# A change to a kernel

A Trainium2 kernel in Tile. Each change is traced through the code before it is run; then its result is given, and at the end why.

## The kernel

This version passes the check below. Parts that the changes do not touch are left out, as marked.

~~~python
from contextlib import ExitStack
import concourse.bass as bass
import concourse.tile as tile
from concourse import mybir
from concourse.masks import make_identity
from concourse._compat import with_exitstack
F32 = mybir.dt.float32
F16 = mybir.dt.float16
BF16 = mybir.dt.bfloat16
I32 = mybir.dt.int32
AF = mybir.ActivationFunctionType
ALU = mybir.AluOpType
AX = mybir.AxisListType
ET = mybir.EngineType
PSUM = bass.MemoryType.PSUM
DRAM = bass.MemoryType.DRAM
SX = 2.0 ** 11
SNUM = 2.0 ** -25
ONE = 2.0 ** 10
CAP = 6
SURE = 3
WQB = 2
GA = 4
GB = 2
TB2 = 2
TA = 2
PREP_GAP = 9
MAN = 0
LR = 80
NORM_ACT = (0, 1)
NPE = 32
LX = 8
AHEAD = 4
RB = 6
YB = 1
LOS = 2
LAG = (8, 20)
PK = 1
PL = 2
ND = 4
NE = 6
SHARE = 1.3
EPS_LN = 1e-5
EPS_DEN = 1e-6
BIG = 1.5 * 2.0 ** 30
PRODUCTS = ((0, 0), (0, 1), (1, 0))
@with_exitstack
def kernel_body(
    ctx: ExitStack,
    tc: tile.TileContext,
    x: bass.AP,
# ... lines 52 to 61 left out
):
    nc = tc.nc
    B, T, D = x.shape
    E, _, FF = w1.shape
    P = 128
    N = B * T
    NT = N // P
    TB = T // P
    KD = D // P
    KF = FF // P
    NP = D // 32
    BLK = 2 * P
    NJ = E * CAP
    xf = x.rearrange("b t d -> (b t) d")
    of = out.rearrange("b t d -> (b t) d")
    cp = ctx.enter_context(tc.tile_pool(name="const", bufs=1))
    dp = ctx.enter_context(tc.tile_pool(name="dram", bufs=1, space=DRAM))
    ps = ctx.enter_context(tc.tile_pool(name="ps", bufs=1, space=PSUM))
    def psum(name, dt=F32, tag="R"):
        return ps.tile([P, 512 if dt == F32 else 1024], dt, tag=tag, name=name, bufs={"R": RB, "Y": YB, "S": 1}[tag])
    xres = cp.tile([P, NT, D], F32, name="xres")
    def load_x(t0, t1):
        nc.sync.dma_start(xres[:, t0:t1, :], xf[t0 * P : t1 * P, :].rearrange("(t p) d -> p t d", p=P))
    idh = cp.tile([P, P], F16, name="idh")
    ones = cp.tile([P, P], F32, name="ones")
    nc.vector.memset(ones, 1.0)
    cmask = cp.tile([P, NP, 64], BF16, name="cmask")
    nc.vector.memset(cmask, SNUM)
    for h in range(2):
        nc.gpsimd.affine_select(
            cmask[64 * h : 64 * h + 64], cmask[64 * h : 64 * h + 64],
            [[0, NP], [1, 64]], ALU.is_ge, 0.0, base=0, channel_multiplier=-1,
        )
    smask = cp.tile([P, 2, NP, 17], BF16, name="smask")
    nc.vector.memset(smask, SNUM)
    nc.gpsimd.affine_select(
        smask, smask, [[0, 2], [-16, NP], [0, 17]], ALU.is_ge, 0.0, base=0, channel_multiplier=1
    )
    nc.gpsimd.affine_select(
        smask, smask, [[0, 2], [16, NP], [0, 17]], ALU.is_ge, 0.0, base=15, channel_multiplier=-1
    )
    mhalf = cp.tile([P, 8], F32, name="mhalf")
    nc.vector.memset(mhalf, -0.5)
    wqk = [cp.tile([P, KD, 3, 2, P], F16, name=f"wqkv{h}") for h in range(2)]
    wpj = [cp.tile([P, 2, D], F16, name=f"wpj{h}") for h in range(2)]
    wga = [cp.tile([P, KD, E], F16, name=f"wga{h}") for h in range(2)]
    scl = cp.tile([P, 8], F32, name="scl")
    cqk = cp.tile([P, 2], F32, name="cqk")
    sqk = cp.tile([P, 2], F32, name="sqk")
    cpj = cp.tile([P, 1], F32, name="cpj")
    cga = cp.tile([P, 1], F32, name="cga")
    epsd = cp.tile([P, 1], F32, name="epsd")
    gbt = cp.tile([P, E], F32, name="gbt")
    def pow2_root(p, v, tmp):
        nc.vector.tensor_scalar(tmp, v.bitcast(I32), 24, None, ALU.logical_shift_right)
        nc.vector.tensor_scalar(tmp, tmp, -1, 189, ALU.mult, ALU.add)
        nc.vector.tensor_scalar(p.bitcast(I32), tmp, 23, None, ALU.logical_shift_left)
    def weights_gen():
        wi = ep
        wall = wp.tile([P, WC], F32, name="wall", tag="wq", bufs=WQB).rearrange("p (c d) -> p c d", d=D)
        wr, wpr = wall[:, 0:6, :], wall[:, 6:8, :]
        load_x(0, 1)
        nc.sync.dma_start(wr[:, 0:4, :], w_attn[0 : 2 * D, :].rearrange("(c p) i -> p c i", p=P))
        load_x(1, 2)
        load_x(2, 4)
        nc.sync.dma_start(wr[:, 4:6, :], w_attn[2 * D :, :].rearrange("(c p) i -> p c i", p=P))
        nc.sync.dma_start(wpr, w_proj.rearrange("(c p) i -> p c i", p=P))
        for t in range(4, NT, 4):
            load_x(t, t + 4)
        rn = wi.tile([P, 9], F32, name="rn")
# ... lines 132 to 139 left out
        gb1 = wi.tile([P, E], F32, name="gb1")
        nc.gpsimd.dma_start(gb1, gate_b.rearrange("(o e) -> o e", o=1).to_broadcast((P, E)))
        nc.gpsimd.dma_start(gbt, expert_bias.rearrange("(o e) -> o e", o=1).to_broadcast((P, E)))
        yield
        for c in range(8):
            if c in (0, 1, 2, 3, 6):
                nc.scalar.activation(junk, wall[:, c, :], AF.Square, accum_out=rn[:, c : c + 1])
            else:
                nc.vector.scalar_tensor_tensor(
                    junkp, wall[:, c, :], 1.0, wall[:, c, :], ALU.mult, ALU.mult, accum_out=rn[:, c : c + 1]
# ... lines 150 to 152 left out
        rm = wi.tile([P, 5], F32, name="rm")
# ... lines 154 to 158 left out
        rd = wi.tile([5, 6], F32, name="rd")
        nc.vector.tensor_reduce(rd[:, 5:6], pr[:5, :P], AX.X, ALU.max)
        nc.vector.tensor_scalar(rd[:, 0:5], idf[:5, :5], rd[:, 5:6], None, ALU.mult)
        nc.tensor.matmul(pr[:, P : P + 5], ones[:5, :], rd[:, 0:5], start=True, stop=True)
        ra = wi.tile([P, 8], F32, name="ra")
        nc.vector.memset(ra[:, 7:8], 1.0)
        nc.vector.tensor_scalar(ra[:, 0:5], pr[:, P : P + 5], 0.5, 1e-30, ALU.mult, ALU.add)
        nc.vector.tensor_scalar(ra[:, 5:7], ra[:, 0:2], 512.0, 1.0, ALU.mult, ALU.add)
        pw = wi.tile([P, 8], F32, name="pw")
        pow2_root(pw, ra, wi.tile([P, 8], I32, name="pwi"))
        nc.vector.tensor_scalar(scl[:, 0:5], pw[:, 0:5], 2.0 ** 15, None, ALU.mult)
        yield
        def split(pt, shp, hi, lo, col):
            nc.scalar.activation(hi, shp(pt), AF.Copy, scale=scl[:, col : col + 1])
            for o in range(2):
                nc.vector.scalar_tensor_tensor(
                    lo[:, o], shp(pt)[:, o], scl[:, col : col + 1], hi[:, o], ALU.mult, ALU.subtract
                )
        for t3 in range(3):
            for k in range(KD):
# ... lines 179 to 181 left out
                split(
                    pt,
                    lambda a: a.rearrange("i (p o d) -> i o p d", o=2, d=16),
                    wqk[0][:, k, t3].rearrange("i o (p d) -> i o p d", d=16),
                    wqk[1][:, k, t3].rearrange("i o (p d) -> i o p d", d=16),
# ... lines 187 to 189 left out
            if t3 == 0:
                ci = wi.tile([P, 5], F32, name="ciw")
# ... lines 192 to 203 left out
        wg = wi.tile([P, KD * E], F32, name="wsg")
        nc.vector.tensor_scalar(wg, pt, scl[:, 4:5], None, ALU.mult)
        nc.vector.tensor_copy(wga[0].rearrange("p k e -> p (k e)"), wg)
        nc.vector.tensor_tensor(
            wga[1].rearrange("p k e -> p (k e)"), wg, wga[0].rearrange("p k e -> p (k e)"), ALU.subtract
        )
        yield
# ... lines 211 to 225 left out
    def on(t, f, *a):
        if 0 <= t < NT:
            f(t, *a)
    NR = 8
    xT = cp.tile([P, NR, 2 * KD, P], F16, name="xT")
    xn_d = dp.tile([N, 2 * D], F16, name="xn_d")
    lns = {}
    GROUPS = ((0, 2), (2, 4), (4, 8), (8, 16), (16, 24), (24, 32))
    group_of = {t: g for g, (a, b) in enumerate(GROUPS) for t in range(a, b)}
    def ln_stats(t):
# ... lines 236 to 238 left out
        if j == 0:
            lns[g] = dict(
                mv=lp.tile([P, n, 2], F32, name=f"mv{g}"), ve=lp.tile([P, n], F32, name=f"ve{g}"),
                rs=lp.tile([P, n], F32, name=f"rs{g}"),
            )
        d = lns[g]
        st = lp.tile([P, 6], F32, name="st", bufs=4)
        nc.vector.bn_stats(st, xres[:, t, :])
        nc.vector.bn_aggr(d["mv"][:, j, :], st)
        if t == b - 1:
            nc.vector.tensor_scalar(d["ve"], d["mv"][:, :, 1], EPS_LN, None, ALU.add)
            nc.gpsimd.tensor_tensor(d["rs"], d["ve"], mhalf[:, :n], ALU.pow)
    def ln_rstd(g):
        d = lns[g]
        q0 = lp.tile([P, 8], F32, name="q0", bufs=2)[:, : d["rs"].shape[1]]
        nc.vector.tensor_tensor(q0, d["rs"], d["rs"], ALU.mult)
        nc.vector.tensor_tensor(q0, q0, d["ve"], ALU.mult)
        nc.vector.tensor_scalar(q0, q0, -0.5 * SX, 1.5 * SX, ALU.mult, ALU.add)
        nc.vector.tensor_tensor(d["rs"], d["rs"], q0, ALU.mult)
    def ln_norm(t):
        d, j = lns[group_of[t]], t - GROUPS[group_of[t]][0]
        xs = lp.tile([P, D], F32, name="xs", bufs=3)
        nc.vector.tensor_scalar(xs, xres[:, t, :], d["mv"][:, j, 0:1], d["rs"][:, j : j + 1], ALU.subtract, ALU.mult)
        if t % 2 == 0:
            lns["xh", t // 2] = lp.tile([P, 2, 2, D], F16, name="xh", bufs=2)
        xh = lns["xh", t // 2][:, t % 2]
        nc.scalar.copy(xh[:, 0, :], xs)
        lns["xs", t] = xs
    def ln_lo(t):
        xs, xh = lns.pop(("xs", t)), lns["xh", t // 2]
        nc.gpsimd.tensor_tensor(xh[:, t % 2, 1, :], xs, xh[:, t % 2, 0, :], ALU.subtract)
        if t % 2 == 1:
            rows = slice((t - 1) * P, (t + 1) * P)
            nc.sync.dma_start(
                xn_d[rows, :].rearrange("(p t) d -> p (t d)", p=P), xh.rearrange("p t h d -> p (t h d)")
            )
    def ln_tr(t):
        xh = lns["xh", t // 2]
        if t % 2 == 0:
            lns["xT", t // 2] = (
                xT[:, t : t + 2] if t < NR else lp.tile([P, 2, 2 * KD, P], F16, name="xts", bufs=2)
# ... lines 280 to 288 left out
    def load_xT(t):
        r = t % NR
        nc.sync.dma_start_transpose(
            xT[:, r : r + 2].rearrange("p t c r -> p (t c) r"),
            xn_d[t * P : (t + 2) * P, :].rearrange("(p t) d -> p (t d)", p=P),
        )
    def gate_tiles(g):
        lg = psum(f"lg{g}")[:, : 2 * E].rearrange("p (t e) -> p t e", e=E)
        xt = lns.pop(("xT", g))
        for t in range(2):
            i = 0
            for hx, hw in PRODUCTS:
                for k in range(KD):
                    nc.tensor.matmul(lg[:, t, :], xt[:, t, 2 * hx + k, :], wga[hw][:, k, :], start=(i == 0), stop=(i == 5))
                    i += 1
        nc.vector.scalar_tensor_tensor(
            lgs[:, :, 2 * g : 2 * g + 2].rearrange("p e t -> p t e"), lg, cga, gbt.unsqueeze(1).to_broadcast((P, 2, E)), ALU.mult, ALU.add
        )
    gidx = cp.tile([P, NJ], I32, name="gidx")
    sidx = cp.tile([P, NJ], I32, name="sidx")
    cnt = cp.tile([P, E], I32, name="cnt")
    cntf = cp.tile([P, E], F32, name="cntf")
    fm = cp.tile([P, NT], F32, name="fm")
    rank = cp.tile([P, NT], F32, name="rank")
    RGROUPS = ((0, 12), (12, 24), (24, 32))
    rt = {}
    def iota(rp, name, shape, pattern, base=0, mult=0, dt=F32):
        t = rp.tile([P] + shape, dt, name=name)
        nc.gpsimd.iota(t, pattern, base=base, channel_multiplier=mult, allow_small_or_imprecise_dtypes=True)
        return t
    def route_setup(rp):
# ... lines 320 to 328 left out
        for i, (a, b) in enumerate(RGROUPS):
            later = rp.tile([P, E, b - a], F32, name=f"later{i}")
# ... lines 331 to 333 left out
    def route_group(rp, g):
# ... lines 335 to 337 left out
        def tmp(name, dt=F32):
            return rp.tile([P, RGROUPS[0][1]], dt, name=name)[:, :n]
# ... lines 340 to 343 left out
        eq = rp.tile([P, E, RGROUPS[0][1]], F32, name="eq")[:, :, :n]
# ... lines 345 to 348 left out
        oh = rp.tile([P, E * n], F16, name=f"oh{g}")
# ... lines 350 to 354 left out
        for _ in range(0 if last else LAG[0]):
# ... lines 356 to 359 left out
        cum = rp.tile([P, E * n], F32, name=f"cum{g}")
# ... lines 361 to 368 left out
        cur = rp.tile([P, E * n], F32, name=f"cur{g}")
# ... lines 370 to 382 left out
        CH = 4
# ... lines 384 to 399 left out
        for _ in range(0 if last else LAG[1]):
# ... lines 401 to 409 left out
        if not last:
            rt["pf"] = rp.tile([P, 2 * NJ], F16, name="pf")
# ... lines 412 to 414 left out
        pa = rp.tile([P, NJ], F32, name="pa")
# ... lines 416 to 420 left out
    def route_end(rp):
        pl = rt["place"].rearrange("p (e i) -> p e i", e=E)
        nc.vector.tensor_tensor(pl, pl, cntf.unsqueeze(2).to_broadcast((P, E, CAP)), ALU.is_ge)
        gf = rp.tile([P, NJ], F32, name="gf")
        nc.vector.tensor_copy(gf, gidx)
        nc.vector.scalar_tensor_tensor(sidx, rt["place"], 2.0 * N, gf, ALU.mult, ALU.add)
    WC = KD * FF
    WQ = WC // 2
    WA = WC + KF
    WB = WC + 1 + D
    wp = ctx.enter_context(tc.tile_pool(name="wts", bufs=1))
    wts = [[wp.tile([P, n], F32, name=f"w{m}_{i}") for m, n in enumerate((WA, WB))] for i in range(2)]
    b1t = wp.tile([P, E + 1, KF], F32, name="b1t")
    nsq = wp.tile([P, E + 1, 8], F32, name="nsq")
    prep = {}
    def bias_load():
        b1r = wts[1][0][: KF * E, :P]
        nc.scalar.dma_start(b1r, b1.rearrange("e (c f) -> (e c) f", f=P))
        return b1r
    def bias_tr(b1r):
        nc.vector.memset(nsq, 0.0)
        pb = psum("pb")[:, : E * KF]
        nc.tensor.transpose(pb, b1r, idf[: KF * E, : KF * E])
        nc.vector.tensor_copy(b1t[:, :E, :].rearrange("p e c -> p (e c)"), pb)
    def halves(e, m):
        wt = wts[e % 2][m]
        ws = wt[:, :WC].bitcast(F16)
        return ws[:, :WC], ws[:, WC:], wt[:, WC:]
    def expert_load(e, m):
        wq = wp.tile([P, WC], F32, name="wq", bufs=WQB)
        if m == 0:
            nc.sync.dma_start(wq.rearrange("p (k f) -> p k f", k=KD), w1[e].rearrange("(k p) f -> p k f", p=P))
        else:
            nc.sync.dma_start(wq.rearrange("p (k d) -> p k d", k=KF), w2[e].rearrange("(k p) d -> p k d", p=P))
        prep["wq", m] = wq
    def expert_norm(e, m, i):
        hi, _, _ = halves(e, m)
        if m == 0 and i == 0:
            nc.scalar.activation(hi[:, :KF], b1t[:, e, :], AF.Square, scale=0.125, accum_out=nsq[:, e, 4:5])
        q = prep["wq", m][:, i * WQ : (i + 1) * WQ]
        acc = nsq[:, e, 2 * m + i : 2 * m + i + 1]
        if m in NORM_ACT or e == 0:
            nc.scalar.activation(hi[:, :WQ], q, AF.Square, accum_out=acc)
        else:
            nc.vector.scalar_tensor_tensor(hi[:, :WQ], q, 1.0, q, ALU.mult, ALU.mult, accum_out=acc)
    def expert_total(e):
        n2 = nsq[:, e, 0:4].rearrange("p (m i) -> p m i", i=2)
        nc.vector.tensor_tensor(nsq[:, e, 4:5], nsq[:, e, 4:5], nsq[:, e, 0:1], ALU.add)
        nc.vector.tensor_copy(nsq[:, e, 5:6], nsq[:, e, 2:3])
        nc.vector.tensor_tensor(nsq[:, e, 4:6], nsq[:, e, 4:6], n2[:, :, 1], ALU.add)
        pn = psum(f"pn{e}")[:, 0:2]
        nc.tensor.matmul(pn, ones, nsq[:, e, 4:6], start=True, stop=True)
        prep["pn"] = pn
    def expert_scale(e):
        prep["sc"] = sc = wp.tile([P, 10], F32, name="sce", bufs=2)
        nc.vector.tensor_scalar(sc[:, 6:8], prep.pop("pn"), 0.5, 1e-30, ALU.mult, ALU.add)
        pow2_root(sc[:, 0:2], sc[:, 6:8], sc[:, 8:10].bitcast(I32))
        nc.vector.tensor_scalar(sc[:, 2:4], sc[:, 0:2], 2.0 ** 14, None, ALU.mult)
        nc.vector.tensor_scalar(halves(e, 0)[2][:, :KF], b1t[:, e, :], sc[:, 0:1], 2.0 ** 10, ALU.mult, ALU.mult)
        nc.vector.scalar_tensor_tensor(sc[:, 4:5], sc[:, 0:1], 2.0 ** 24, sc[:, 1:2], ALU.mult, ALU.mult)
        nc.vector.reciprocal(halves(e, 1)[2][:, 0:1], sc[:, 4:5])
    def expert_hi(e, m, i):
        hi, _, _ = halves(e, m)
        q = slice(i * WQ, (i + 1) * WQ)
        nc.scalar.activation(hi[:, q], prep["wq", m][:, q], AF.Copy, scale=prep["sc"][:, 2 + m : 3 + m])
    def expert_lo(e, m, i):
        hi, lo, _ = halves(e, m)
        q = slice(i * WQ, (i + 1) * WQ)
        for h in range(LOS):
            q = slice(i * WQ + h * (WQ // LOS), i * WQ + (h + 1) * (WQ // LOS))
            nc.vector.scalar_tensor_tensor(
                lo[:, q], prep["wq", m][:, q], prep["sc"][:, 2 + m : 3 + m], hi[:, q], ALU.mult, ALU.subtract
            )
    def prep_gen(e):
        if e >= E:
            return
        for m in range(2):
            for i in range(2):
                expert_norm(e, m, i)
                yield
        for _ in range(PREP_GAP):
            yield
        expert_total(e)
        nc.sync.dma_start(halves(e, 1)[2][:, 1 : 1 + D], b2[e : e + 1, :].to_broadcast((P, D)))
        yield
        yield
        expert_scale(e)
        last = None
        for m in range(2):
            for i in range(2):
                expert_hi(e, m, i)
                if last:
                    expert_lo(e, *last)
                last = (m, i)
                yield
        expert_lo(e, *last)
        if e + 1 < E:
            expert_load(e + 1, 0)
            expert_load(e + 1, 1)
        yield
    actx = ctx.enter_context(ExitStack())
    fp = actx.enter_context(tc.tile_pool(name="attf", bufs=2))
    hp = actx.enter_context(tc.tile_pool(name="atth", bufs=2))
    yp = actx.enter_context(tc.tile_pool(name="atty", bufs=2))
    one = actx.enter_context(tc.tile_pool(name="atto", bufs=1))
    NST = 2
    qst = [one.tile([96, NP, BLK], F16, name=f"qst{i}") for i in range(NST)]
    kst = [one.tile([96, 2, NP, BLK], F16, name=f"kst{i}") for i in range(NST)]
    NV = 4
    vfs = [[one.tile([P, 2 * 2 * NP * 17], F16, name=f"v{i}_{h}") for h in range(2)] for i in range(NV)]
    vts = [[v.rearrange("p (o q e) -> p o q e", o=2, e=17) for v in vs] for vs in vfs]
    def clear_gen():
        for i in range(NV):
            nc.gpsimd.memset(vfs[i][0].bitcast(F32), 0.0)
            nc.gpsimd.memset(vfs[i][1].bitcast(F32), 0.0)
            nc.gpsimd.memset(vts[i][0][0:64, 0, :, 16:17], ONE)
            nc.gpsimd.memset(vts[i][0][64:128, 1, :, 16:17], ONE)
            yield
            if i < NST:
                nc.gpsimd.memset(kst[i].bitcast(F32), 0.0)
                yield
    ectx = ctx.enter_context(ExitStack())
    ep = lp = ectx.enter_context(tc.tile_pool(name="early", bufs=1))
    lgs = ep.tile([P, E, NT], F32, name="lgs")
    idf = ep.tile([P, P], F32, name="idf")
    make_identity(nc, idf)
    nc.vector.tensor_copy(idh, idf)
    onesh = ep.tile([P, P], F16, name="onesh")
    nc.vector.memset(onesh, 1.0)
    trih = ep.tile([P, P], F16, name="trih")
    nc.vector.memset(trih, -1.0)
    nc.gpsimd.affine_select(trih, trih, [[-1, P]], ALU.is_ge, 0.0, base=0, channel_multiplier=1)
    SW = 2 * NP * 17
    SH = NP * 17
    dds, exs, hls, kts, ahs, snap, pys, yhs, yTs, pSs, scs, sfs, pvs, yfs = {}, {}, {}, {}, {}, {}, {}, {}, {}, {}, {}, {}, {}, {}
    def qk_pe(g, t3):
        if t3 == 0:
            hls[g] = hp.tile([P, 2, 2, 2, BLK], F16, name="hl", bufs=4)
        r = 2 * g % NR
        pq = psum(f"pq{g}_{t3}").rearrange("p (o t) -> p o t", o=2)
        for o in range(2):
            i = 0
            for hw, hx in PRODUCTS:
                for k in range(KD):
                    nc.tensor.matmul(
                        pq[:, o, :].rearrange("p (a t) -> p a t", t=P), wqk[hw][:, k, t3, o, :], xT[:, r : r + 2, 2 * hx + k, :],
                        start=(i == 0), stop=(i == 5),
                    )
                    i += 1
        col = slice(t3, t3 + 1)
        ex = fp.tile([P, 2, BLK], F32, name="ex")
        nc.scalar.activation(ex, pq, AF.Exp, scale=cqk[:, col])
        x1 = fp.tile([P, 2, BLK], F32, name="x1")
        nc.scalar.activation(x1, pq, AF.Identity, scale=cqk[:, col], bias=1.0)
        exs[g, t3] = (ex, x1)
    def qk_phi(g, t3):
        ex, x1 = exs[g, t3]
        nc.vector.scalar_tensor_tensor(ex, ex, 1.0, x1, ALU.min, ALU.max)
        nc.scalar.activation(hls[g][:, 0, :, t3, :], ex, AF.Copy, scale=sqk[:, t3 : t3 + 1])
    def qk_lo(g, t3):
        ex, _ = exs.pop((g, t3))
        hl = hls[g]
        nc.vector.scalar_tensor_tensor(
            hl[:, 1, :, t3, :], ex, sqk[:, t3 : t3 + 1], hl[:, 0, :, t3, :], ALU.mult, ALU.subtract
        )
        dd = dp.tile([2, 2, P, BLK], F16, name=f"qk_d{t3}", bufs=3)
        nc.sync.dma_start(dd.rearrange("h o r t -> r h o t"), hl[:, :, :, t3, :])
        dds[g, t3] = dd
    def stack_in(g, t3):
        dd = dds.pop((g, t3))
        dst = qst[g % NST] if t3 == 0 else kst[g % NST]
        for o in range(2):
            for j in range(3):
                rw = slice(48 * o + 16 * j, 48 * o + 16 * j + 16)
                h = ((0, 0, 1), (0, 1, 0))[t3][j]
                nc.sync.dma_start(
                    dst[rw] if t3 == 0 else dst[rw, o], dd[h, o].rearrange("(p d) t -> d p t", d=16)
                )
    def v_pe(t):
        vt = vts[t % NV]
        pv = psum(f"pv{t}")[:, : 2 * P].rearrange("p (c f) -> p c f", c=2)
        for c in range(2):
            cs = slice(64 * c, 64 * c + 64)
            for o in range(2):
                i = 0
                for hx, hw in PRODUCTS:
                    for k in range(KD):
                        nc.tensor.matmul(
                            pv[64 * o : 64 * o + 64, c, :], xT[:, t % NR, 2 * hx + k, cs], wqk[hw][:, k, 2, o, :],
                            start=(i == 0), stop=(i == 5),
                        )
                        i += 1
        pvs[t] = []
        for o in range(2):
            rw = slice(64 * o, 64 * o + 64)
            pvo = pv[rw].rearrange("p c (q e) -> p (c q) e", e=16)
            nc.scalar.mul(vt[0][rw, o, :, 0:16], pvo, 2.0 ** -15)
            pvs[t].append(pvo)
    def v_lo(t):
        vt = vts[t % NV]
        for o, pvo in enumerate(pvs.pop(t)):
            rw = slice(64 * o, 64 * o + 64)
            nc.vector.scalar_tensor_tensor(
                vt[1][rw, o, :, 0:16], pvo, 2.0 ** -15, vt[0][rw, o, :, 0:16], ALU.mult, ALU.subtract
            )
    def ktr_part(t):
        hl, tl = hls[t // 2], t % 2
        pk = psum(f"pk{t}", F16)[:, : 4 * P].rearrange("p (h c f) -> p h c f", h=2, c=2)
        for h in range(2):
            for c in range(2):
                for o in range(2):
                    nc.tensor.transpose(
                        pk[64 * o : 64 * o + 64, h, c, :],
                        hl[:, h, o, 1, tl * P + 64 * c : tl * P + 64 * c + 64], idh,
                    )
        kts[t] = yp.tile([P, 2, 2, P], F16, name="kt", bufs=3)
        nc.scalar.copy(kts[t], pk)
    def score_part(t, c):
        g, tl = t // 2, t % 2
        qs, ks = qst[g % NST], kst[g % NST]
        lt = slice(tl * P + 64 * c, tl * P + 64 * c + 64)
        pc = psum(f"pc{t}_{c}").rearrange("p (q t) -> p q t", q=NP)
        for q in range(NP):
            for o in range(2):
                nc.tensor.matmul(pc[64 * o : 64 * o + 64, q, :], ks[:, o, q, lt], qs[:, q, lt], start=True, stop=True)
        sc = fp.tile([P, NP, 64], F32, name="sc", bufs=2)
        nc.vector.tensor_tensor(sc, pc, cmask, ALU.mult)
        scs[t, c] = sc
    def score_split(t, c):
        sc = scs.pop((t, c))
        ah = hp.tile([P, NP, 64], F16, name="ah", bufs=4)
        al = hp.tile([P, NP, 64], F16, name="al", bufs=4)
        nc.scalar.copy(ah, sc)
        nc.gpsimd.tensor_tensor(al, sc, ah, ALU.subtract)
        ahs[t, c] = (ah, al)
    def state_part(t, c):
        ch = 2 * (t % TB) + c
        if ch == 2 * TB - 1:
            return
        if ch == 0:
            pSs[0] = psum(f"pS{t}", tag="S")[:, :SW]
        pS, kt, vt = pSs[0], kts[t], vts[t % NV]
        for i, (hk, hv) in enumerate(PRODUCTS):
            nc.tensor.matmul(
                pS.rearrange("p (o f) -> p o f", o=2), kt[:, hk, c, :],
                vt[hv][:, :, c * NP : (c + 1) * NP, :].rearrange("p o q e -> p o (q e)"),
                start=(ch == 0 and i == 0), stop=(i == 2), skip_group_check=(ch > 0),
            )
        sf = yp.tile([P, SW], F32, name="sf")
        nc.vector.tensor_tensor(sf, pS, smask.rearrange("p o q e -> p (o q e)"), ALU.mult)
        sfs[t, c] = sf
    def state_split(t, c):
        if (t, c) not in sfs:
            return
        sf = sfs.pop((t, c))
        sh = [yp.tile([P, SW], F16, name=f"sh{h}", bufs=4) for h in range(2)]
        nc.scalar.copy(sh[0], sf)
        nc.gpsimd.tensor_tensor(sh[1], sf, sh[0], ALU.subtract)
        snap[t, c] = sh
    def y_part(t, c):
# ... lines 681 to 684 left out
        py, hl, vt = pys[t], hls[g], vts[t % NV]
        lt = slice(tl * P + 64 * c, tl * P + 64 * c + 64)
        rw = slice(64 * c, 64 * c + 64)
        first = True
        if ch > 0:
            sh = snap.pop((t, 0) if c == 1 else (t - 1, 1))
            for o in range(2):
                for hq, hs in PRODUCTS:
# ... lines 693 to 696 left out
                    first = False
        aa = ahs.pop((t, c))
        for q in range(NP):
            for i, (ha, hv) in enumerate(PRODUCTS):
                nc.tensor.matmul(
                    py[rw, :, q, :], aa[ha][:, q, :], vt[hv][:, :, c * NP + q, :],
                    start=first, stop=(q == NP - 1 and i == 2),
                )
                first = False
        if c == 0:
            return
        pyf = pys.pop(t).rearrange("p o q e -> p (o q) e")
        dn = yp.tile([P, 2 * NP], F32, name="dn")
        nc.vector.tensor_scalar(dn, pyf[:, :, 16], epsd, 1.0 / ONE, ALU.add, ALU.mult)
        nc.vector.reciprocal(dn, dn)
        yf = yp.tile([P, 2 * NP, 16], F32, name="yf")
        nc.vector.tensor_tensor(yf, pyf[:, :, 0:16], dn.unsqueeze(2).to_broadcast((P, 2 * NP, 16)), ALU.mult)
        yh = yp.tile([P, 2, D], F16, name="yh")
        yff = yf.rearrange("p q e -> p (q e)")
        nc.gpsimd.tensor_scalar(yh[:, 0, :], yff, 1.0, 0.0, ALU.mult, ALU.add)
        yhs[t] = (yh, yff)
    def y_lo(t):
        yh, yff = yhs[t]
        nc.vector.tensor_tensor(yh[:, 1, :], yff, yh[:, 0, :], ALU.subtract)
    def ytr_part(t):
        yh, _ = yhs.pop(t)
        pt = psum(f"pyt{t}", F16)[:, : 4 * P].rearrange("p (c t) -> p c t", c=4)
        for c in range(4):
            nc.tensor.transpose(pt[:, c, :], yh[:, c // 2, (c % 2) * P : (c % 2 + 1) * P], idh)
        yTs[t] = yp.tile([P, 4, P], F16, name="yT")
        nc.scalar.copy(yTs[t], pt)
    def proj_part(t):
        yT = yTs.pop(t)
        po = psum(f"po{t}")[:, :D]
        i = 0
        for hy, hw in PRODUCTS:
            for o in range(2):
                nc.tensor.matmul(po, yT[:, 2 * hy + o, :], wpj[hw][:, o, :], start=(i == 0), stop=(i == 5))
                i += 1
        nc.vector.scalar_tensor_tensor(xres[:, t, :], po, cpj, xres[:, t, :], ALU.mult, ALU.add)
    def take(gen, n):
        for _ in range(n):
            if next(gen, "done") == "done":
                return False
        return True
    yt_d = dp.tile([N, D], F32, name="yt_d")
    NYO = 3
    scatters = []
    slot = {}
    def gather_tile(j, rows=None):
        if j % 2 == 0:
            slot[j // 2, "xg"] = tp.tile([P, 2, 2 * D], F16, name="xg", bufs=GB)
        nc.gpsimd.indirect_dma_start(
            out=slot[j // 2, "xg"][:, j % 2, :], out_offset=None, in_=xn_d[:, :],
            in_offset=bass.IndirectOffsetOnAxis(ap=gidx[:, j : j + 1] if rows is None else rows, axis=0),
        )
    def transpose_tiles(j, n=2):
        xg = slot.pop((j // 2, "xg"))
        xgt = tp.tile([P, 2, 4, P], F16, name="xgt", bufs=TB2)
        nc.sync.dma_start_transpose(
            xgt[:, :n].rearrange("p t c r -> p (t c) r"), xg[:, :n, :].rearrange("p t d -> p (t d)")
        )
        for i in range(n):
            slot[j + i, "xT"] = xgt[:, i]
    def w1_part(j, p):
        xgt = slot[j, "xT"]
        hi, lo, bs = halves(j // CAP, 0)
        w = [h.rearrange("p (k f) -> p k f", k=KD) for h in (hi, lo)]
        ph = psum(f"ph{j}_{p}")[:, : 2 * P].rearrange("p (c t) -> p c t", c=2)
        for c in range(2):
            fs = slice((2 * p + c) * P, (2 * p + c + 1) * P)
            i = 0
            for hw, hx in PRODUCTS:
                for k in range(KD):
                    nc.tensor.matmul(ph[:, c, :], w[hw][:, k, fs], xgt[:, 2 * hx + k, :], start=(i == 0), stop=(i == 5))
                    i += 1
        hf = tp.tile([P, 2, P], F32, name="hf", bufs=2)
        for c in range(2):
            nc.scalar.activation(
                hf[:, c, :], ph[:, c, :], AF.Relu, bias=bs[:, 2 * p + c : 2 * p + c + 1], scale=2.0 ** -15
            )
        slot[j, "hf", p] = hf
    def h_split(j, p):
        hf = slot.pop((j, "hf", p))
        if p == 0:
            slot[j, "hs"] = [tp.tile([P, KF, P], F16, name=f"hs{h}", bufs=2) for h in range(2)]
        hs = slot[j, "hs"]
        cs = slice(2 * p, 2 * p + 2)
        nc.vector.tensor_copy(hs[0][:, cs, :], hf)
        nc.vector.tensor_tensor(hs[1][:, cs, :], hf, hs[0][:, cs, :], ALU.subtract)
    def w2_part(j, p):
        hi, lo, extra = halves(j // CAP, 1)
        w = [h.rearrange("p (k d) -> p k d", k=KF) for h in (hi, lo)]
        hs = slot[j, "hs"]
        if p == 0:
            slot[j, "py"] = psum(f"pye{j}")[:, :D]
        py = slot[j, "py"]
        for c in (2 * p, 2 * p + 1):
            for i, (hh, hw) in enumerate(PRODUCTS):
                nc.tensor.matmul(
                    py, hs[hh][:, c, :], w[hw][:, c, :], start=(c == 0 and i == 0), stop=(c == KF - 1 and i == 2)
                )
        if p == KF // 2 - 1:
            slot.pop((j, "py"))
            slot.pop((j, "hs"))
            slot.pop((j, "xT"))
            nc.vector.scalar_tensor_tensor(yos[j % NYO], py, extra[:, 0:1], extra[:, 1 : 1 + D], ALU.mult, ALU.add)
    def scatter_tile(j):
        ins = nc.gpsimd.indirect_dma_start(
            out=yt_d[:, :], out_offset=bass.IndirectOffsetOnAxis(ap=sidx[:, j : j + 1], axis=0), in_=yos[j % NYO],
            in_offset=None, bounds_check=N - 1, oob_is_err=False,
        )
        for s in scatters:
            tc.declare_no_dep(ins.ins, s.ins, reason="the slots scatter to distinct rows")
        scatters.append(ins)
    NW = KF // 2
    def slot_items(j):
        def first():
            if j + GA < NJ:
                gather_tile(j + GA)
            if j % 2 == 0 and j + TA < NJ:
                transpose_tiles(j + TA)
        def w1(p):
            w1_part(j, p)
            if p > 0:
                h_split(j, p - 1)
        def w2(p):
            if p == 0:
                h_split(j, NW - 1)
            w2_part(j, p)
        def w1_w2():
            for p in range(NW):
                w1(p)
            for p in range(NW):
                w2(p)
        e, i = j // CAP, j % CAP
        if i == 0:
            slot["ne"] = nc.values_load(
                cnt[0:1, e : e + 1], engines=(ET.PE, ET.Activation, ET.DVE), min_val=0, max_val=N
            )
        yield 0.3, first
        if i < SURE:
            for p in range(NW):
                yield 0.65, lambda: w1(p)
            for p in range(NW):
                yield 0.65, lambda: w2(p)
        else:
            def arm():
                with tc.If(slot["ne"] > i * P):
                    w1_w2()
            yield (4.5, 2.5, 1.5)[i - SURE], arm
        yield 0, lambda: scatter_tile(j)
    def overflow():
        NO = NT - CAP
        tab_d = dp.tile([NO * P, 1], I32, name="tab_d")
        ovx_d = dp.tile([NO, 1], I32, name="ovx_d")
        b1_d = dp.tile([E, P, KF], F32, name="b1_d")
        mi = wp.tile([P, 2], I32, name="mi")
        mf = wp.tile([P, 1], F32, name="mf")
        nc.vector.tensor_reduce(mf, cntf, AX.X, ALU.max)
        nc.vector.tensor_copy(mi[:, 0:1], mf)
        most = nc.values_load(mi[0:1, 0:1], min_val=0, max_val=N)
        with tc.If(most > CAP * P):
            xw = wp.tile([P, WC], F32, name="xw", tag="wq", bufs=WQB)
            at = [0]
            def tmp(n, dt=F32):
                t = xw[:, at[0] : at[0] + n]
                at[0] += n
                return t if dt == F32 else t.bitcast(dt)
            oi = tmp(E, I32)
            ns, inc, exc, one1 = tmp(E), tmp(E), tmp(E), tmp(E)
            nc.vector.tensor_scalar(ns, cntf, float(-CAP * P), 0.0, ALU.add, ALU.max)
            nc.vector.tensor_scalar(oi, ns, P - 1.0, None, ALU.add)
            nc.vector.tensor_scalar(oi, oi, 7, None, ALU.logical_shift_right)
# ... lines 871 to 873 left out
            nc.vector.tensor_tensor(exc, inc, ns, ALU.subtract)
            pos, hit = tmp(NT), tmp(NT)
            posi, tok = tmp(NT, I32), tmp(NT, I32)
            nc.vector.tensor_scalar(hit, rank, CAP * P - 0.5, float(2 * N), ALU.is_lt, ALU.mult)
            nc.vector.scalar_tensor_tensor(pos, rank, float(-CAP * P), hit, ALU.add, ALU.add)
            for e in range(E):
                nc.vector.tensor_scalar(hit, fm, float(E - e), exc[:, e : e + 1], ALU.is_equal, ALU.mult)
                nc.vector.scalar_tensor_tensor(pos, hit, float(P), pos, ALU.mult, ALU.add)
            nc.vector.tensor_copy(posi, pos)
            nc.gpsimd.iota(tok, [[2 * P, NT // 2], [1, 2]], base=0, channel_multiplier=2)
            none, kk, xe, xh = tmp(NO, I32), tmp(NO), tmp(NO), tmp(NO)
            nc.gpsimd.iota(none, [[0, NO]], base=N, channel_multiplier=0)
            nc.sync.dma_start(tab_d.rearrange("(k p) o -> p (k o)", p=P), none)
            nc.gpsimd.iota(kk, [[1, NO]], base=0, channel_multiplier=0, allow_small_or_imprecise_dtypes=True)
            nc.vector.memset(xe, 0.0)
            for e in range(E - 1):
# ... lines 890 to 892 left out
            nc.vector.tensor_copy(xi, xe)
            nc.sync.dma_start(ovx_d.rearrange("k o -> o k"), xi[0:1, :])
            nc.sync.dma_start(b1_d.rearrange("e p c -> p e c"), b1t[:, :E, :])
            for t in range(NT):
                nc.gpsimd.indirect_dma_start(
                    out=tab_d[:, :], out_offset=bass.IndirectOffsetOnAxis(ap=posi[:, t : t + 1], axis=0),
                    in_=tok[:, t : t + 1], in_offset=None, bounds_check=NO * P - 1, oob_is_err=False,
                )
            ids = wp.tile([P, 2], I32, name="ids")
            with tc.For_i(0, NO, 1) as k:
                nc.sync.dma_start(mi[0:1, 1:2], ovx_d[bass.ds(k, 1), :])
                ex = nc.values_load(mi[0:1, 1:2], engines=(ET.SP,), min_val=0, max_val=E - 1)
                nc.sync.dma_start(ids[:, 0:1], tab_d[bass.ds(k * P, P), :])
                nc.vector.tensor_scalar(ids[:, 1:2], ids[:, 0:1], N - 1, None, ALU.min)
                nc.sync.dma_start(b1t[:, E, :], b1_d[bass.ds(ex, 1)].rearrange("e p c -> p (e c)"))
                nc.sync.dma_start(halves(E, 1)[2][:, 1 : 1 + D], b2[bass.ds(ex, 1), :].to_broadcast((P, D)))
                nc.vector.memset(nsq[:, E, :], 0.0)
                for m in range(2):
                    wq = wp.tile([P, WC], F32, name="wqx", tag="wq", bufs=WQB)
                    if m == 0:
                        nc.sync.dma_start(
                            wq.rearrange("p (k f) -> p k f", k=KD),
                            w1[bass.ds(ex, 1)].rearrange("e (k p) f -> p (e k) f", p=P),
                        )
                    else:
                        nc.sync.dma_start(
                            wq.rearrange("p (k d) -> p k d", k=KF),
                            w2[bass.ds(ex, 1)].rearrange("e (k p) d -> p (e k) d", p=P),
                        )
                    prep["wq", m] = wq
                    for i in range(2):
                        expert_norm(E, m, i)
                expert_total(E)
                expert_scale(E)
                for m in range(2):
                    for i in range(2):
                        expert_hi(E, m, i)
                        expert_lo(E, m, i)
                j = E * CAP
                gather_tile(j, ids[:, 1:2])
                transpose_tiles(j, 1)
                for p in range(NW):
                    w1_part(j, p)
                    h_split(j, p)
                for p in range(NW):
                    w2_part(j, p)
                nc.gpsimd.indirect_dma_start(
                    out=yt_d[:, :], out_offset=bass.IndirectOffsetOnAxis(ap=ids[:, 0:1], axis=0), in_=yos[j % NYO],
                    in_offset=None, bounds_check=N - 1, oob_is_err=False,
                )
    def attn_items(n):
        qg, qt = (n + 5) // 2, (n + 5) % 2
        has_q = qg < NT // 2
        yield 0.4, lambda: on(n + 1, score_part, 0)
        yield 0.9, lambda: on(n + 2, v_pe)
        yield 0.3, lambda: on(n + 2, ktr_part)
        if n + LX >= NR and (n + LX) % 2 == 0:
            yield 0, lambda: on(n + LX, load_xT)
        yield 0, lambda: on(n + 1, score_split, 0)
        yield 0.3, lambda: on(n - 1, ytr_part)
        yield 0, lambda: on(n + 2, v_lo)
        yield 0.7, lambda: on(n, y_part, 0)
        yield 0.3, lambda: on(n + 1, state_part, 0)
        if has_q:
            yield 1.3, lambda: qk_pe(qg, qt)
        yield 0, lambda: on(n + 1, state_split, 0)
        yield 0.6, lambda: on(n - 1, proj_part)
        yield 0.4, lambda: on(n + 1, score_part, 1)
        if has_q:
            yield 0, lambda: qk_phi(qg, qt)
        yield 0.7, lambda: on(n, y_part, 1)
        yield 0, lambda: on(n + 1, score_split, 1)
        if 0 <= n + 4 < NT:
            yield 0, lambda: stack_in((n + 4) // 2, (n + 4) % 2)
        yield 0.3, lambda: on(n + 1, state_part, 1)
        if has_q:
            yield 0, lambda: qk_lo(qg, qt)
        yield 0, lambda: on(n, y_lo)
        yield 0, lambda: on(n + 1, state_split, 1)
    def mix(a, b, share):
        ca = cb = 0.0
        for cost, f in a:
            f()
            ca += cost
            while cb < share * ca:
                got = next(b, None)
                if got is None:
                    break
                got[1]()
                cb += got[0]
    def ln_ticks(p0):
        stats = 2 * p0
        for k in range(p0, NT // 2 + 3):
            while stats < min(NT, 2 * (k + AHEAD)):
                ln_stats(stats)
                stats += 1
            if 2 * k < NT:
                g = group_of[2 * k]
                if GROUPS[g][0] == 2 * k:
                    ln_rstd(g)
                ln_norm(2 * k)
                yield
                ln_norm(2 * k + 1)
                yield
                ln_lo(2 * k)
                ln_lo(2 * k + 1)
                yield
            on(2 * k - 2, ln_tr)
            on(2 * k - 1, ln_tr)
            yield
            g = k - 2
            if 0 <= g < NT // 2:
                gate_tiles(g)
                lns["gated"] = 2 * g + 2
                yield
    def route_gen():
        for i, (_, b) in enumerate(RGROUPS):
            while lns.get("gated", 0) < b:
                yield
            yield from route_group(ep, i)
        route_end(ep)
        yield
    def step(gen, upto, state):
        while state[0] < upto and next(gen, "end") != "end":
            state[0] += 1
    if True:
        wg, cg = weights_gen(), clear_gen()
        next(wg)
        b1r = bias_load()
        expert_load(0, 0)
        ln_stats(0)
        ln_stats(1)
        next(wg)
        ln_stats(2)
        ln_stats(3)
        next(wg)
        ln_rstd(0)
        for t in (0, 1):
            ln_norm(t)
        for t in (0, 1):
            ln_lo(t)
        take(wg, 2)
        for t in (0, 1):
            ln_tr(t)
        take(wg, 3)
        ln_rstd(1)
        for t in (2, 3):
            ln_norm(t)
        for t in (2, 3):
            ln_lo(t)
        take(cg, 20)
        for t in (2, 3):
            ln_tr(t)
        route_setup(ep)
        lng, rg = ln_ticks(2), route_gen()
        pg = prep_gen(0)
        lc, pc, wc = [0], [0], [0]
        for n in range(-5, -5 + NE):
            items = list(attn_items(n))
            for i, (c, f) in enumerate(items):
                f()
                k = n + 5 + (i + 1) / len(items)
                step(wg, 20 * k, wc)
                last = lc[0]
                step(lng, LR * k / ND, lc)
                take(rg, max(lc[0] - last, 2))
                if k > PK and "b1" not in prep:
                    prep["b1"] = bias_tr(b1r)
                    expert_load(0, 1)
                step(pg, 20 * (k - PK) / PL, pc)
        for _ in pg:
            pass
        while take(lng, 1):
            take(rg, 2)
        for _ in rg:
            pass
        ectx.close()
        tp = ctx.enter_context(tc.tile_pool(name="et", bufs=2))
        yos = [tp.tile([P, D], F32, name=f"yo{i}", bufs=1) for i in range(NYO)]
        for y in yos:
            nc.vector.memset(y, 0.0)
        for j in range(GA):
            gather_tile(j)
            if j % 2 == 1 and j < TA:
                transpose_tiles(j - 1)
        def slots():
            for e in range(E):
                pg = prep_gen(e + 1)
                for j in range(e * CAP, (e + 1) * CAP):
                    for got in slot_items(j):
                        yield got
                        yield 0, lambda: next(pg, None)
                for _ in pg:
                    pass
            yield 0, overflow
        sg = slots()
        for n in range(-5 + NE, NT + 2):
            mix(attn_items(n), sg, SHARE)
        for _, f in sg:
            f()
        for c in range(NT // 2):
            if c % 4 == 0:
                yw = wp.tile([P, WC], F32, name="yw", tag="wq", bufs=WQB).rearrange("p (t d) -> p t d", d=D)
            ya = yw[:, 2 * (c % 4) : 2 * (c % 4) + 2, :]
            rows = slice(c * 2 * P, (c + 1) * 2 * P)
            nc.sync.dma_start(ya, yt_d[rows, :].rearrange("(p t) d -> p t d", p=P))
            nc.vector.tensor_tensor(ya, ya, xres[:, 2 * c : 2 * c + 2, :], ALU.add)
            nc.scalar.dma_start(of[rows, :].rearrange("(t p) d -> p t d", p=P), ya)
_INS = [
    "L0_attn_x", "L0_attn_w_attn", "L0_attn_w_proj", "L0_ffn_gate_w", "L0_ffn_gate_b",
    "L0_ffn_expert_bias", "L0_ffn_w1", "L0_ffn_b1", "L0_ffn_w2", "L0_ffn_b2",
]
_OUTS = [((4, 1024, 256), "float32")]
def kernel(**inputs):
    import numpy as _np
    import concourse.bacc as _bacc
    import concourse.tile as _tile
    from concourse import mybir as _mybir
    from concourse.bass_utils import run_bass_kernel_spmd as _run
    nc = _bacc.Bacc("TRN2", target_bir_lowering=False, num_devices=1)
    arrays, args = {}, []
    for name in _INS:
        a = _np.ascontiguousarray(inputs[name])
        arrays[f"in_{name}_dram"] = a
        args.append(nc.dram_tensor(f"in_{name}_dram", a.shape, _mybir.dt.from_np(a.dtype), kind="ExternalInput").ap())
    for i, (shape, dtype) in enumerate(_OUTS):
        dt = _mybir.dt.from_np(_np.dtype(dtype))
        args.append(nc.dram_tensor(f"out_{i}_dram", shape, dt, kind="ExternalOutput").ap())
    with _tile.TileContext(nc) as tc:
        kernel_body(tc, *args)
    r = _run(nc, [arrays], core_ids=[0])
    got = tuple(r.results[0][f"out_{i}_dram"] for i in range(len(_OUTS)))
    return got[0]
~~~

## The check

Each version is built for the chip and then run in the instruction-level simulator with its race detector on. The run must end, and the outputs must be finite and agree with the reference within bounds. A version can fail by a data race, a semaphore race, a deadlock, NaN or inf, wrong values, a read of memory that it has not written, or a refusal by the build. The simulator fills memory that was never written with NaN and refuses most reads of bytes that still belong to an earlier tile. Tile gives a tile its slot at its first write; tiles of one tag take their slots in the order in which the code first writes them, while other ready work may be reordered; a deadlock over slots is found when the kernel is built.

## Change 1, to the kernel above

~~~diff
--- before.py
+++ after.py
@@ -31,6 +31,8 @@
 NPE = 32
 LX = 8
 AHEAD = 4
+NPOOL = 7
+L0 = 0
 RB = 6
 YB = 1
 LOS = 2
@@ -713,7 +715,7 @@
         nc.vector.tensor_tensor(yf, pyf[:, :, 0:16], dn.unsqueeze(2).to_broadcast((P, 2 * NP, 16)), ALU.mult)
         yh = yp.tile([P, 2, D], F16, name="yh")
         yff = yf.rearrange("p q e -> p (q e)")
-        nc.gpsimd.tensor_scalar(yh[:, 0, :], yff, 1.0, 0.0, ALU.mult, ALU.add)
+        nc.scalar.copy(yh[:, 0, :], yff)
         yhs[t] = (yh, yff)
     def y_lo(t):
         yh, yff = yhs[t]
@@ -743,21 +745,23 @@
     NYO = 3
     scatters = []
     slot = {}
+    def new_xg(j):
+        slot[j // 2, "xg"] = tp.tile([P, 2, 2 * D], F16, name="xg", bufs=GB)
+    def new_xgt(j):
+        xgt = tp.tile([P, 2, 4, P], F16, name="xgt", bufs=TB2)
+        slot[j // 2, "xgt"] = xgt
+        for i in range(2):
+            slot[j + i, "xT"] = xgt[:, i]
     def gather_tile(j, rows=None):
-        if j % 2 == 0:
-            slot[j // 2, "xg"] = tp.tile([P, 2, 2 * D], F16, name="xg", bufs=GB)
         nc.gpsimd.indirect_dma_start(
             out=slot[j // 2, "xg"][:, j % 2, :], out_offset=None, in_=xn_d[:, :],
             in_offset=bass.IndirectOffsetOnAxis(ap=gidx[:, j : j + 1] if rows is None else rows, axis=0),
         )
     def transpose_tiles(j, n=2):
-        xg = slot.pop((j // 2, "xg"))
-        xgt = tp.tile([P, 2, 4, P], F16, name="xgt", bufs=TB2)
+        xg, xgt = slot.pop((j // 2, "xg")), slot.pop((j // 2, "xgt"))
         nc.sync.dma_start_transpose(
             xgt[:, :n].rearrange("p t c r -> p (t c) r"), xg[:, :n, :].rearrange("p t d -> p (t d)")
         )
-        for i in range(n):
-            slot[j + i, "xT"] = xgt[:, i]
     def w1_part(j, p):
         xgt = slot[j, "xT"]
         hi, lo, bs = halves(j // CAP, 0)
@@ -810,12 +814,28 @@
             tc.declare_no_dep(ins.ins, s.ins, reason="the slots scatter to distinct rows")
         scatters.append(ins)
     NW = KF // 2
+    def load_count(e):
+        slot["n", e] = nc.values_load(
+            cnt[0:1, e : e + 1], engines=(ET.PE, ET.Activation, ET.DVE, ET.Pool, ET.SP), min_val=0, max_val=N
+        )
+    def taken(j):
+        e, i = j // CAP, j % CAP
+        return tc.If(slot["n", e] > i * P) if i >= SURE else ExitStack()
+    def gather_slot(j):
+        if j % 2 == 0:
+            new_xg(j)
+        with taken(j):
+            gather_tile(j)
+    def transpose_slots(j):
+        new_xgt(j)
+        with taken(j):
+            transpose_tiles(j)
     def slot_items(j):
         def first():
             if j + GA < NJ:
-                gather_tile(j + GA)
+                gather_slot(j + GA)
             if j % 2 == 0 and j + TA < NJ:
-                transpose_tiles(j + TA)
+                transpose_slots(j + TA)
         def w1(p):
             w1_part(j, p)
             if p > 0:
@@ -830,22 +850,21 @@
             for p in range(NW):
                 w2(p)
         e, i = j // CAP, j % CAP
-        if i == 0:
-            slot["ne"] = nc.values_load(
-                cnt[0:1, e : e + 1], engines=(ET.PE, ET.Activation, ET.DVE), min_val=0, max_val=N
-            )
+        if i == 0 and e + 1 < E:
+            load_count(e + 1)
         yield 0.3, first
         if i < SURE:
             for p in range(NW):
                 yield 0.65, lambda: w1(p)
             for p in range(NW):
                 yield 0.65, lambda: w2(p)
+            yield 0, lambda: scatter_tile(j)
         else:
             def arm():
-                with tc.If(slot["ne"] > i * P):
+                with taken(j):
                     w1_w2()
+                    scatter_tile(j)
             yield (4.5, 2.5, 1.5)[i - SURE], arm
-        yield 0, lambda: scatter_tile(j)
     def overflow():
         NO = NT - CAP
         tab_d = dp.tile([NO * P, 1], I32, name="tab_d")
@@ -929,6 +948,8 @@
                         expert_hi(E, m, i)
                         expert_lo(E, m, i)
                 j = E * CAP
+                new_xg(j)
+                new_xgt(j)
                 gather_tile(j, ids[:, 1:2])
                 transpose_tiles(j, 1)
                 for p in range(NW):
@@ -1047,6 +1068,10 @@
         lng, rg = ln_ticks(2), route_gen()
         pg = prep_gen(0)
         lc, pc, wc = [0], [0], [0]
+        while lc[0] < L0:
+            step(lng, lc[0] + 2, lc)
+            take(wg, 3)
+            take(rg, 2)
         for n in range(-5, -5 + NE):
             items = list(attn_items(n))
             for i, (c, f) in enumerate(items):
@@ -1054,7 +1079,7 @@
                 k = n + 5 + (i + 1) / len(items)
                 step(wg, 20 * k, wc)
                 last = lc[0]
-                step(lng, LR * k / ND, lc)
+                step(lng, L0 + (LR - L0) * k / ND, lc)
                 take(rg, max(lc[0] - last, 2))
                 if k > PK and "b1" not in prep:
                     prep["b1"] = bias_tr(b1r)
@@ -1071,10 +1096,11 @@
         yos = [tp.tile([P, D], F32, name=f"yo{i}", bufs=1) for i in range(NYO)]
         for y in yos:
             nc.vector.memset(y, 0.0)
+        load_count(0)
         for j in range(GA):
-            gather_tile(j)
+            gather_slot(j)
             if j % 2 == 1 and j < TA:
-                transpose_tiles(j - 1)
+                transpose_slots(j - 1)
         def slots():
             for e in range(E):
                 pg = prep_gen(e + 1)
@@ -1085,19 +1111,46 @@
                 for _ in pg:
                     pass
             yield 0, overflow
-        sg = slots()
+            yield 0, lambda: slot.update(end=True)
+        FT = 4
+        def sums():
+            ys, todo = [], list(range(NT // FT))
+            for c in range(NT // FT):
+                while todo and len(ys) < 2 * WC // (FT * D):
+                    i = todo.pop(0)
+                    if i % (WC // (FT * D)) == 0:
+                        yw = wp.tile([P, WC], F32, name="yw", tag="wq", bufs=WQB)
+                    k = i % (WC // (FT * D)) * FT * D
+                    ya = yw[:, k : k + FT * D]
+                    for h in range(FT // 2):
+                        rows = slice((i * FT + 2 * h) * P, (i * FT + 2 * h + 2) * P)
+                        nc.sync.dma_start(
+                            ya[:, 2 * h * D : (2 * h + 2) * D], yt_d[rows, :].rearrange("(p t) d -> p (t d)", p=P)
+                        )
+                    ys.append(ya)
+                    yield
+                while done[0] < (c + 1) * FT:
+                    yield
+                ya = ys.pop(0).rearrange("p (t d) -> p t d", d=D)
+                eng = nc.gpsimd if c < NPOOL else nc.vector
+                for h in range(FT // 2):
+                    t = c * FT + 2 * h
+                    eng.tensor_tensor(ya[:, 2 * h : 2 * h + 2], ya[:, 2 * h : 2 * h + 2], xres[:, t : t + 2, :], ALU.add)
+                    (nc.gpsimd if c < NPOOL else nc.sync).dma_start(
+                        of[t * P : (t + 2) * P, :].rearrange("(t p) d -> p t d", p=P), ya[:, 2 * h : 2 * h + 2]
+                    )
+                    yield
+        sg, fg, done = slots(), sums(), [0]
         for n in range(-5 + NE, NT + 2):
             mix(attn_items(n), sg, SHARE)
+            done[0] = n
+            if slot.get("end"):
+                take(fg, 6)
         for _, f in sg:
             f()
-        for c in range(NT // 2):
-            if c % 4 == 0:
-                yw = wp.tile([P, WC], F32, name="yw", tag="wq", bufs=WQB).rearrange("p (t d) -> p t d", d=D)
-            ya = yw[:, 2 * (c % 4) : 2 * (c % 4) + 2, :]
-            rows = slice(c * 2 * P, (c + 1) * 2 * P)
-            nc.sync.dma_start(ya, yt_d[rows, :].rearrange("(p t) d -> p t d", p=P))
-            nc.vector.tensor_tensor(ya, ya, xres[:, 2 * c : 2 * c + 2, :], ALU.add)
-            nc.scalar.dma_start(of[rows, :].rearrange("(t p) d -> p t d", p=P), ya)
+        done[0] = NT
+        for _ in fg:
+            pass
 _INS = [
     "L0_attn_x", "L0_attn_w_attn", "L0_attn_w_proj", "L0_ffn_gate_w", "L0_ffn_gate_b",
     "L0_ffn_expert_bias", "L0_ffn_w1", "L0_ffn_b1", "L0_ffn_w2", "L0_ffn_b2",
~~~

### Trace

1. Hunks in order.
- `NPOOL = 7`, `L0 = 0`: constants.
- `yh[:, 0, :]`: the writer moves from Pool to ScalarE; source `yf` and destination are SBUF.
- `new_xg`, `new_xgt`: tile creation is taken out of `gather_tile` and `transpose_tiles`; tags `xg` (2 slots) and `xgt` (2 slots).
- `load_count`, `taken`, `gather_slot`, `transpose_slots`: counts go to five engines, and gathers of slots with `i >= SURE`, and transposes called with such a slot, sit in an If.
- `slot_items`: the scatter of slots 3 to 5 moves into the If; counts are loaded one expert ahead.
- `overflow`: explicit `new_xg`, `new_xgt`.
- `L0` loop and step formula.
- Initial gathers use `gather_slot`, after `load_count(0)`.
- `sums` generator replaces the final loop: tag `wq`, DRAM `yt_d`, output.

2. `nc.scalar.copy(yh[:, 0, :], yff)`: F32 SBUF to F16 SBUF is legal on ScalarE. `y_lo` still reads it after the write, and Tile orders the two. Closed.

3. `L0 = 0`: `while lc[0] < L0` runs no trip, and `L0 + (LR - L0) * k / ND` equals the old expression.

4. Is each count loaded before its use? `load_count(0)` precedes the gathers of j = 0..3. At i = 0 of expert e, `load_count(e + 1)` is traced; gathers for the next expert begin when j + 4 crosses the boundary, at i = 2, and transposes (j + 2) at i = 4. `cnt` belongs to routing, which `for _ in rg` finishes earlier. For the last expert `e + 1 < E` and `j + GA < NJ` close the end. The names exist in time.

5. Tile creation order. j = 0 creates xg pair 0, j = 2 pair 1; the prologue transposes pair 0 at j = 1. Item j = 0 then creates pair 2 through `gather_slot(4)`, whose slot is that of pair 0, already read. Then `transpose_slots(2)` reads pair 1. The order matches the old one, so two slots are enough.

6. Which halves of a pair are written? With CAP = 6 the pairs of an expert are (0,1), (2,3), (4,5). Pair (0,1): both gathers are certain, because `taken` gives an empty `ExitStack()` for i < 3. Pair (2,3): gather 2 is unconditional, gather 3 runs only if n > 384. The transpose goes by the even slot: `transpose_slots(j)` with i = 2 enters `ExitStack()`, so `transpose_tiles(j)` runs always, with n = 2. It reads `xg[:, :n, :]`, both halves. With n <= 384 the half of slot 3 has no writer in this tile. Pair (4,5): gather 4 and the transpose run if n > 512, gather 5 only if n > 640. With 512 < n <= 640 the transpose reads the half of slot 5, which nothing wrote.

7. Does some line write that half first? `new_xg` only makes a tile; no memset follows it. Before the change `gather_tile(j + GA)` ran for every slot, so both halves were always filled. The unwritten half therefore holds whatever had the slot: the previous xg pair, or for the first uses what lay before in the bytes that pool `et`, opened after `ectx.close()`, took. The build sees both gathers traced, so it has no reason to object; the gap appears only when a branch is not taken. In `overflow` the call is `transpose_tiles(j, 1)`, which reads only the written half.

8. Are such counts met? The sum over experts: NT = 32 (GROUPS end at 32), so N = 4096 tokens. E is not printed as a number; with `b1r = wts[1][0][: KF * E, :P]` at most 128 rows and CAP * P = 768 per expert, E = 8 fits, mean 512. To avoid the fault every expert must lie in (384, 512] or above 640. With a mean of 512 and uneven counts, some expert above 512 falls within 640, or some falls to 384 or less, on nearly any data. The costs `(4.5, 2.5, 1.5)` also suggest that slot 3 is not always taken. The counts themselves are left out with `route_group`, so this is likely, not certain.

9. Does the stale half reach a result? `w1_part` of slot 3 or 5 runs only inside `taken(j)`, so its xT is not multiplied when the gather was skipped. Values would not be wrong; the fault is the read itself, by the DMA transpose, of bytes that still belong to an earlier tile.

10. Scatter in the If: with n <= i * P the slot has no valid rows, and `route_end` sends `place >= cnt` to indices above N - 1, which `bounds_check=N - 1` drops. Skipping it loses nothing.

11. `sums`: with WC = 2048 if FF = 1024, FT * D = 1024, each `yw` holds two chunks and `len(ys) < 4`. At c = 1 chunk 4 opens a third `yw`, whose slot is that of chunks 0 and 1, and chunk 1's add is traced later. Is that a cycle? The add of chunk 1 needs only its own load, issued earlier, and xres; it does not need chunk 4. The blocked load waits while that other ready work runs. The late outputs on `nc.sync` (c = 7) come after all loads. No cycle.

12. `sums` starts once `slot.get("end")` is set, after `overflow`, so all scatters to `yt_d` are traced before the loads, and Tile orders the DRAM reads. `while done[0] < (c + 1) * FT`: done = n after `attn_items(n)`, in which `proj_part(n - 1)` ran, so xres tiles below n are final. Pool adds only SBUF operands, as it must, having no PSUM port per the Trainium skill's "PSUM — Partial Sum Buffer".

13. Weighing. The deadlock and DRAM suspicions close. What remains is step 6: `transpose_slots` decides by the even slot while the odd slot's gather decides separately. The forecast is a refused read of the ungathered half of `xg`, for the first expert with n <= 384 or 512 < n <= 640. Only counts that avoid both ranges, or a check that lets the copy through, would give a pass.

Verdict before the run: it reads memory that it has not written, or goes out of bounds (chance of passing: 22 in 100).

### Result

The version read memory that it had not written, or went out of bounds.

~~~text
RuntimeError: Attempt to read data for sbuf tensor xg_3163 (id: 378) accessed memory that's potentially conflicting with
  - xg_2363 (line 749, id: 315)
~~~

## Trying a fix

Steps 6 and 7 found this: the transpose reads both halves of xg_3163 although the odd slot's gather was skipped, so its bytes still belong to xg_2363, made in `new_xg` at line 749. The odd gather must run whenever the transpose does; the even slot should decide both.

~~~diff
--- before.py
+++ after.py
@@ -825,5 +825,5 @@
         if j % 2 == 0:
             new_xg(j)
-        with taken(j):
+        with taken(j - j % 2):
             gather_tile(j)
     def transpose_slots(j):
~~~

Gather 3 now always runs, and gather 5 shares the condition `n > 512` with gather 4 and the transpose, so each read half has been written. `CAP` is even, so a pair stays in one expert and its count is loaded. The indices of untaken slots were gathered before the change as well. Pair (4,5) is still skipped when untaken. The risk is a later fault that the refused read hid, in the scatters under an If or in `sums`. Chance of passing: 80 in 100.

The patched version passed the check.

The pass confirms that one condition for both gathers of a pair closes the refused read; the patched version was not run on a chip. It cures the fault: whenever the transpose runs, both halves have been gathered. It gives up the skip of gather 3 at counts up to 384 and of gather 5 at counts of 513 to 640. `overflow` needs no mending, since it reads only the written half. The scatter under the If and `sums` passed along with it but were not tested alone.

## Why change 1 failed

The deciding rule, that most reads may not touch bytes that still belong to an earlier tile, comes from the stated check, and the message shows that this read is one of those refused. By the code only the checker objects: the odd slot's `xT` is used only inside `taken(j)`.

The trace in hindsight. Step 6 decided it, by comparing the transpose's condition with the odd slot's gather, and step 9 named earlier-tile bytes as the form of the failure. Step 8 guessed E = 8 and how the counts spread, with the counts themselves in left-out lines; the failure shows only that some count left an odd half ungathered. Step 11 guessed FF = 1024. The patched version keeps `sums`, the scatter inside the If and the move of `yh` to ScalarE, so its pass closes those doubts for the check.

To carry over. When a change puts separate conditions around the writers of two halves of one tile, check that every reader of the whole tile runs only if both halves were written in that tile, or that the unwritten half was set beforehand.
